# A change to a kernel

A Trainium2 kernel in raw Bass. Each change is traced through the code before it is run; then its result is given, and at the end why.

## The inputs

The reference program's inputs, by name, type and shape:

~~~text
x: float32 [12500, 256]
src: int32 [200000]
dst: int32 [200000]
edge_attr_96: float32 [200000, 96]
L0_gnn_u: float32 [8, 64]
L0_gnn_W1: float32 [608, 1024]
L0_gnn_b1: float32 [1024]
L0_gnn_W2: float32 [1024, 256]
L0_gnn_b2: float32 [256]
L1_gnn_W1: float32 [256, 256]
L1_gnn_att_src1: float32 [4, 64]
L1_gnn_att_dst1: float32 [4, 64]
L1_gnn_b1: float32 [256]
L1_gnn_W2: float32 [256, 256]
L1_gnn_att_src2: float32 [1, 256]
L1_gnn_att_dst2: float32 [1, 256]
L1_gnn_b2: float32 [256]
~~~

## The kernel

This version passes the check below. Parts that the changes do not touch are left out, as marked.

~~~python
import numpy as np
from contextlib import ExitStack, contextmanager
import concourse.bass as bass
from concourse import mybir
F32 = mybir.dt.float32
BF16 = mybir.dt.bfloat16
I32 = mybir.dt.int32
ALU = mybir.AluOpType
ACT = mybir.ActivationFunctionType
AX = mybir.AxisListType
P = 128
XF = 256
EF = 96
# ... lines 14 to 16 left out
TB = 26
SLOTS = TB + 1
# ... lines 19 to 34 left out
    def sem(name):
        used.append(nc.alloc_semaphore(f"{tag}_{name}"))
        return used[-1]
# ... lines 38 to 43 left out
        self.eng, self.sem, self.n = eng, sem, 0
# ... lines 45 to 48 left out
def structure(nc, s, io, dr, keep):
    NT, NP, NI, KT, NB, ET, EP = s.NT, s.NP, s.NI, s.KT, s.NB, s.ET, s.EP
    JB = 14
    with stage(nc, "structure") as (c, sem):
        sb = lambda n, sh, dt=F32: c.enter_context(nc.sbuf_tensor(n, sh, dt))
# ... lines 54 to 64 left out
        rows = sb("rows", [P, 2, JB, P], I32)
# ... lines 66 to 234 left out
def masks(nc, s, dr, keep):
    NI, KT, NB = s.NI, s.KT, s.NB
    with stage(nc, "masks") as (c, sem):
        sb = lambda n, sh, dt=F32: c.enter_context(nc.sbuf_tensor(n, sh, dt))
        D, Nx, S = keep["D"], keep["Nx"], keep["S"]
# ... lines 240 to 251 left out
        both = sb("both", [1, NI])
# ... lines 253 to 256 left out
        pt = [c.enter_context(nc.psum_tensor(f"pt{i}", [P, 4, P], F32)) for i in range(4)]
# ... lines 258 to 327 left out
        def _(pe):
            pe.wait_ge(ready, 1)
            for n, (q, k0, w) in enumerate(groups):
                if n >= 3:
                    pe.wait_ge(evac, n - 2)
                for k in range(k0, k0 + w):
                    mm = pe.transpose(pt[n % 3][:, k - k0, :], (isl, srcf)[q][:, k, :], keep["ident"][:, :])
# ... lines 335 to 367 left out
        self.n, self.par, self.fills = turn * 2 + i, i % 2, turn + i // 2
# ... lines 369 to 379 left out
    step(Batch(turns, 1, s), after=False)
    step(Batch(turns, 2, s), ahead=False, after=False)
    step(Batch(turns, 3, s), chain=False, ahead=False, after=False)
def attention(nc, s, H, keep, dr, table, acc, adt):
    NT, NI, NB = s.NT, s.NI, s.NB
    W = XF + 2 * H
    HT = H * TB
    D = XF // H
    QT = 8
# ... lines 389 to 394 left out
    with stage(nc, f"attention{H}") as (c, sem):
        sb = lambda n, sh, dt=F32: c.enter_context(nc.sbuf_tensor(f"{n}{H}", sh, dt))
        rows = sb("rows_", [P, 2, TB, W])
# ... lines 398 to 412 left out
        R = sb("R_", [1, H, SLOTS])
# ... lines 414 to 420 left out
        pQ = c.enter_context(nc.psum_tensor(f"pQ{H}", [P, QT, P], F32))
        pA = c.enter_context(nc.psum_tensor(f"pA{H}", [P, 512], F32))
        pS = c.enter_context(nc.psum_tensor(f"pS{H}", [P, 512], F32))
        pG = [c.enter_context(nc.psum_tensor(f"pG{i}{H}", [P, 512], F32)) for i in range(4)]
# ... lines 425 to 452 left out
        def near_at(at, kind, q, ahead=True):
# ... lines 454 to 520 left out
        def _(pe):
            def spans(at, q, ahead):
                pe.wait_ge(near_used, near_at(at, "H", q, ahead))
                for k in CHUNKS[q]:
                    mm = pe.matmul(pQ[:, k - q * QT, :], drow[:, at.par, k, :], keep["nrow"][:, :],
                                   start=True, stop=True, skip_group_check=True)
                mm.then_inc(near_ready, 1)
            def spans_T(at, q, first=False):
# ... lines 529 to 535 left out
                for k in range(ks[0], ks[-1] + 1, 4):
                    w = min(4, ks[-1] + 1 - k)
                    mm = pe.matmul(pQ[:, k - q * QT:k - q * QT + w, :].rearrange("p k e -> p (k e)"), keep["nrow"][:, :],
# ... lines 539 to 541 left out
            def destinations(at, tiles, first=False):
                pe.wait_ge(near_used, NQ if first else near_at(at, "T", NQ - 1) + 1)
                for k in range(TB):
                    mm = pe.matmul(pAD[:, k, :, :].rearrange("p m h -> p (m h)"), onehotT[:, k, :],
# ... lines 546 to 552 left out
            def aggregate(at, ks, ahead=True):
                for k in ks:
# ... lines 555 to 562 left out
                    mm = pe.matmul(pG[(k + 2 * at.par) % 4][:, 0:W], onehot[:, k, :], rows[:, at.par, k, :],
# ... lines 564 to 566 left out
            def step(b, first=False, chain=True, ahead=True, after=True):
# ... lines 568 to 600 left out
                pe.matmul(psF, hot[:, 1, :], keep["ones"][0:1, 0:H], start=False, stop=True,
                          skip_group_check=True).then_inc(cols_ready, 1)
# ... lines 603 to 628 left out
        def _(a):
# ... lines 630 to 644 left out
            def weigh(at, ks):
                for k in ks:
                    for h in range(H):
                        part = rows[:, at.par, k, h * D:(h + 1) * D]
                        ins = a.activation(part, part, ACT.Copy, scale=rows[:, at.par, k, XF + h:XF + h + 1])
# ... lines 650 to 686 left out
        def _(v):
            OPS = 12
            def linked(n):
                def done(ins, k):
                    ins.then_inc(vec, 1)
# ... lines 692 to 697 left out
            def scores(at):
# ... lines 699 to 703 left out
                v.scalar_tensor_tensor(out=z[:, :, :], in0=zv, scalar=0.2, in1=zv,
                                       op0=ALU.mult, op1=ALU.max).then_inc(z_ready, 1)
# ... lines 706 to 714 left out
            def carries(at):
# ... lines 716 to 720 left out
                v.tensor_copy(lrow[:, :, 0:1], R[:, :, TB:SLOTS]).then_inc(vec, 1)
# ... lines 722 to 727 left out
                v.tensor_tensor(cd[:, 0, :, :], R[:, :, 0:TB], recs[:, 2, :, 0:TB], ALU.add).then_inc(vec, 1)
# ... lines 729 to 747 left out
            def weight(at):
                v.wait_ge(w_copied, at.n + 1)
                v.tensor_tensor(rows[:, at.par, :, XF + H:W], pW[:, 1, :, :].rearrange("p h t -> p t h"),
                                keep["last"][:, bass.ds(at.n * TB, TB)].unsqueeze(2).to_broadcast([P, TB, H]),
                                ALU.mult).then_inc(max_copied, 1)
            def weigh(at, q):
                part = rows[:, at.par, 4 * q:4 * q + 4, 0:XF].rearrange("p k (h d) -> p k h d", h=H)
                by = pW[:, 0, :, 4 * q:4 * q + 4].rearrange("p h k -> p k h").unsqueeze(3).to_broadcast([P, 4, H, D])
                v.tensor_tensor(part, part, by, ALU.mult).then_inc(weighed_dve, 1)
            def rescale(at, tile):
# ... lines 758 to 760 left out
                v.tensor_tensor(to, to, scale[:, at.par, :].unsqueeze(2).to_broadcast([P, H, D]),
                                ALU.mult).then_inc(rescaled, 1)
                to = acc[:, bass.ds(tile, 1), XF:XF + H].rearrange("p o h -> p (o h)")
                v.tensor_tensor(to, to, scale[:, at.par, :], ALU.mult).then_inc(rescaled, 1)
                v.wait_ge(rescaled, at.n * 2 + 2)
            def add(at, tile, k):
# ... lines 767 to 771 left out
                v.tensor_tensor(to, to, pG[(k + 2 * at.par) % 4][:, 0:W], ALU.add).then_inc(added, 1)
# ... lines 773 to 805 left out
            v.memset(R[:, :, :], -BIG).then_inc(vec, 1)
# ... lines 807 to 819 left out
        self.par = k % 2
        self.slot = k % per
        self.half = turn + k // per
# ... lines 823 to 834 left out
def edge_chains(nc, s, io, dr, keep):
    EW = s.EP // P
    G = next(g for g in range(16, 0, -1) if EW % g == 0)
    NS = s.NT // 2
    HID = io["w1"].shape[1]
    HC = HID // P
    GF = io["u"].shape[1]
    N2 = 2 * P
    XB = 3
    NG = EW // G
    BUFS = 3
    with stage(nc, "edge_chains") as (c, sem):
        sb = lambda n, sh, dt=F32: c.enter_context(nc.sbuf_tensor(n, sh, dt))
# ... lines 848 to 866 left out
        pE = c.enter_context(nc.psum_tensor("pE", [EF, 4, P], F32))
        pC = c.enter_context(nc.psum_tensor("pC", [P, 2, EF], F32))
# ... lines 869 to 883 left out
        pre = sb("pre", [P, 2, HC, N2])
        pB = c.enter_context(nc.psum_tensor("pB", [P, HC], F32))
        pT = c.enter_context(nc.psum_tensor("pT_pre", [P, 2, N2], F32))
        pH = [c.enter_context(nc.psum_tensor(f"pH{i}", [P, 512], F32)) for i in range(4)]
        x_in = [sem(f"x_pre_in{i}") for i in range(XB)]
        pre_out = [sem("pre_out0"), sem("pre_out1")]
        w_in, bias_ready, bias_added = sem("w1h_in"), sem("bias_sum"), sem("bias_added")
        totals, means, roots = sem("totals"), sem("means"), sem("roots_pre")
        rstds, nbs = sem("rstds"), sem("nbs")
        h_ready, t_ready, t_copied = sem("h_pre_ready"), sem("hT_turned"), sem("hT_copied")
# ... lines 894 to 900 left out
        LAST = (NG - 1) % BUFS
# ... lines 902 to 906 left out
        def _(sp):
            sp.dma_start(nat[:, :], io["dst"].rearrange("(p e) -> p e", p=P)).then_inc(nat_in, 16)
            sp.dma_start(nat_prev[:, :], io["dst_prev"].rearrange("(p e) -> p e", p=P)).then_inc(nat_in, 16)
# ... lines 910 to 915 left out
            sp.dma_start(w1h[:, :, :], io["w1"][0:XF, :].rearrange("(k p) n -> p k n", p=P)).then_inc(w_in, 16)
            sp.dma_start(w1u[:, :], io["w1"][XF + 3 * EF:XF + 3 * EF + GF, :]).then_inc(w_in, 16)
            sp.dma_start(b1[:, :], io["b1"].rearrange("(k p) -> p k", p=P), allow_slow_non_contiguous=True).then_inc(w_in, 16)
            sp.dma_start(u0[:, :], io["u"][0:1, :].rearrange("o f -> f o"), allow_slow_non_contiguous=True).then_inc(w_in, 16)
# ... lines 920 to 937 left out
        def _(a):
# ... lines 939 to 961 left out
            def turned_rows(n):
                a.wait_ge(t_ready, n + 1)
                if n >= 2:
                    a.wait_ge(product, HC * (n - 1))
                a.activation(hT[:, n % 2, :, :], pT[:, :, :], ACT.Copy).then_inc(t_copied, 1)
            def evict(n, ks):
                for k in ks:
                    a.wait_ge(product, HC * n + k + 1)
                    if k == 0 and n >= 2:
                        a.wait_ge(pre_out[n % 2], 16 * (n // 2))
                    a.activation(pre[:, n % 2, k, :], pH[k % 4][:, 0:N2], ACT.Identity, bias=b1[:, k:k + 1]).then_inc(evicted, 1)
# ... lines 973 to 979 left out
            for n in range(NS):
# ... lines 981 to 983 left out
                if n + 1 < NS:
                    normal(n + 1)
                evict(n, range(2, HC - 1))
                if n + 1 < NS:
                    turned_rows(n + 1)
                evict(n, range(HC - 1, HC))
                a.wait_ge(evicted, HC * (n + 1))
                a.dma_start(dr["pre"][n, :, :, :], pre[:, n % 2, :, :]).then_inc(pre_out[n % 2], 16)
            for i in range(2):
                a.wait_ge(pre_out[i], 16 * len(range(i, NS, 2)))
        @block.gpsimd
        def _(g):
# ... lines 996 to 1000 left out
            g.indirect_dma_start(out=fix[:, :, :].rearrange("p m f -> p (m f)"), out_offset=None, in_=dr["rows"],
                                 in_offset=bass.IndirectOffsetOnAxis(ap=head_i[:, 0:1], axis=0)).then_inc(fix_in, 16)
            g.wait_ge(fixed, 2)
            g.indirect_dma_start(out=dr["rows"], out_offset=bass.IndirectOffsetOnAxis(ap=head_i[:, 0:1], axis=0),
# ... lines 1005 to 1007 left out
        def _(pe):
            pe.wait_ge(w_in, 16 * 4)
            for k in range(HC):
                mm = pe.matmul(pB[:, k:k + 1], w1u[:, k * P:(k + 1) * P], u0[:, :], start=True, stop=True,
                               skip_group_check=True)
            mm.then_inc(bias_ready, 1)
            def turn(n):
                pe.wait_ge(h_ready, 2 * n + 2)
                if n >= 1:
                    pe.wait_ge(t_copied, n)
                for t in range(2):
                    for i in range(2):
                        mm = pe.transpose(pT[:, i, t * P:(t + 1) * P], hrow[:, n % 2, t, i * P:(i + 1) * P], keep["ident"][:, :])
                mm.then_inc(t_ready, 1)
            def multiply(n, ks):
                if ks[0] == 0:
                    pe.wait_ge(t_copied, n + 1)
                for k in ks:
                    if HC * n + k >= 4:
                        pe.wait_ge(evicted, HC * n + k - 3)
                    for i in range(2):
                        mm = pe.matmul(pH[k % 4][:, 0:N2], w1h[:, i, k * P:(k + 1) * P], hT[:, n % 2, i, :],
                                       start=(i == 0), stop=(i == 1))
                    mm.then_inc(product, 1)
            turn(0)
            for n in range(NS):
                multiply(n, range(0, HC - 2))
                if n + 1 < NS:
                    turn(n + 1)
                multiply(n, range(HC - 2, HC))
            pe.wait_ge(heads, 2)
            for m in range(2):
                pe.matmul(pE[:, m, :], wide[:, m, :], keep["ident"][:, :], start=True, stop=True, skip_group_check=True)
            pe.wait_ge(chained, 2 * EW)
            for m in range(2):
                mm = pe.transpose(pE[:, 2 + m, :], run[:, LAST, G - 1, m, :], keep["ident"][:, :])
            mm.then_inc(turned, 1)
            pe.wait_ge(carried, 3)
            for m in range(2):
                mm = pe.transpose(pC[:, m, :], carryT[:, m, 0:P], keep["ident"][0:EF, 0:EF])
            mm.then_inc(back, 1)
        @block.vector
        def _(v):
# ... lines 1051 to 1056 left out
            v.tensor_scalar(cut[:, :], same[:, :], -1.0, BIG, ALU.add, ALU.mult).then_inc(masked, 1)
            v.wait_ge(masked, 5)
            def scales(n):
# ... lines 1060 to 1065 left out
                v.tensor_tensor(nb[:, q, :], mean[:, q, :], rstd[:, q, :], ALU.mult).then_inc(nbs, 1)
            for e in range(EW):
# ... lines 1068 to 1071 left out
                if k == G // 2 and g % PAIR == 0 and g // PAIR < NS:
# ... lines 1073 to 1077 left out
                for m, (by, op0, op1) in enumerate(((same, ALU.mult, ALU.add), (cut, ALU.add, ALU.max))):
# ... lines 1079 to 1083 left out
            for n in range(-(-NG // PAIR), NS):
                scales(n)
            v.wait_ge(counted, 2)
            v.scalar_tensor_tensor(out=place[:, 1:EW], in0=same[:, 1:EW], scalar=float(EW), in1=count_i[:, 1:EW],
                                   op0=ALU.mult, op1=ALU.add).then_inc(masked, 1)
# ... lines 1089 to 1098 left out
            v.tensor_tensor(whole[:, 0:1], whole[:, 0:1], same[:, 0:1], ALU.mult).then_inc(masked, 1)
            v.wait_ge(masked, 11)
            v.tensor_scalar(whole[:, 1:2], whole[:, 0:1], -1.0, BIG, ALU.add, ALU.mult).then_inc(masked, 1)
            v.wait_ge(masked, 12)
            for m in range(2):
                v.tensor_copy(wide[:, m, :], whole[:, m:m + 1].to_broadcast([P, EF])).then_inc(masked, 1)
# ... lines 1105 to 1113 left out
            v.tensor_tensor_scan(carryT[:, 0, 1:P + 1], flagT[:, 0, :], endT[:, 0, :], carryT[:, 0, 0:1],
                                 ALU.mult, ALU.add).then_inc(carried, 1)
# ... lines 1116 to 1121 left out
            v.scalar_tensor_tensor(out=fix[:, 0, :], in0=carry[:, 0, :], scalar=same[:, 0:1], in1=fix[:, 0, :],
                                   op0=ALU.mult, op1=ALU.add).then_inc(fixed, 1)
# ... lines 1124 to 1126 left out
def project_attention(v, chain, weights, att, tmp, H):
    for k in range(2):
        for m in range(2):
            chain(v.tensor_tensor(tmp[:, :], weights[:, k, 0:XF], att[:, m, :], ALU.mult))
            chain(v.tensor_reduce(weights[:, k, XF + m * H:XF + (m + 1) * H],
                                  tmp[:, :].rearrange("p (h d) -> p h d", h=H), AX.X, ALU.add))
def node_mlp(nc, s, io, dr, keep):
    NT, NS = s.NT, s.NT // 2
    HID = io["w1"].shape[1]
    HC = HID // P
    H = 4
# ... lines 1138 to 1147 stand in the diff
        att = sb("att", [P, 2, XF])
        tmp = sb("tmp_att", [P, XF])
        has = sb("has", [P, NT])
        inv = sb("inv", [P, NT])
        x = sb("x_rows", [P, 2, 2, XF])
# ... lines 1153 to 1162 stand in the diff
        h1T = sb("h1T", [P, 2, N2])
        grow = sb("g_rows", [P, 2, 2, XF + H])
        st = sb("bn_st", [P, 2, 2, 6])
        mv = sb("bn_mv", [P, 2, 2, 2])
        var = sb("var", [P, 2, 2])
# ... lines 1168 to 1176 stand in the diff
        g_out = [sem("g_out0"), sem("g_out1")]
        w_in, vec, idx_ready = sem("w_in"), sem("vec_c"), sem("idx_ready")
        pre_in = [sem("pre_in0"), sem("pre_in1")]
        hid_ready = sem("hid_ready")
        var_ready = [sem("var_ready0"), sem("var_ready1")]
        root_ready = [sem("root_ready0"), sem("root_ready1")]
        nb_ready = [sem("nb_ready0"), sem("nb_ready1")]
        stats = [sem("stats0"), sem("stats1")]
# ... lines 1185 to 1190 stand in the diff
        passed, passed_pe, passed_v = sem("passed_pool"), sem("passed_pe"), sem("passed_vector")
        block = c.enter_context(nc.Block())
        LOOP = 3
        LOOP_END = LOOP + max(0, (NS - 2 - LOOP) // 2) * 2
        xv = io["x"].rearrange("(s t p) f -> s p t f", p=P, t=2)
        x1v = dr["x1"].rearrange("(s t p) f -> s p t f", p=P, t=2)
        gv = dr["table1"].rearrange("(s t p) f -> s p t f", p=P, t=2)
        tile2 = lambda view, n: view[bass.ds(n, 1), :, :, :].rearrange("o p t f -> (o p) t f")
        def all_steps(eng, step, first=-1):
# ... lines 1200 to 1206 stand in the diff
            for m, name in enumerate(("g1_src", "g1_dst")):
                sp.dma_start(att[:, m, :], io[name].rearrange("h d -> (h d)").unsqueeze(0)
                             .to_broadcast([P, XF])).then_inc(w_in, 16)
            def step(at, n):
                if n is None or n + 2 < NS:
                    if n is None or n >= 0:
                        sp.wait_ge(res_ready, at.n + 1)
                    nxt = at.plus(2)
                    if n is None or n + 2 >= 1:
                        sp.dma_start(x[:, nxt.par, :, :], tile2(xv, nxt.n)).then_inc(x_in[nxt.par], 16)
                        if n is None or n + 2 >= 2:
                            sp.wait_ge(m1_added, at.n * KK + (KK + 2))
                        sp.dma_start(pre[:, nxt.par, :, :], tile2(dr["pre"], nxt.n)).then_inc(pre_in[nxt.par], 16)
                prev = at.plus(-1)
                if n is None or n >= 1:
                    sp.wait_ge(x1_ready, prev.n + 2)
                    sp.dma_start(tile2(x1v, prev.n), x1[:, prev.par, :, :]).then_inc(x1_out[prev.par], 16)
                    sp.wait_ge(go_copied, prev.n * 2 + 3)
                    sp.dma_start(tile2(gv, prev.n), grow[:, prev.par, :, :]).then_inc(g_out[prev.par], 16)
            sp.dma_start(x[:, 0, :, :], tile2(xv, 0)).then_inc(x_in[0], 16)
            sp.dma_start(pre[:, 0, :, :], tile2(dr["pre"], 0)).then_inc(pre_in[0], 16)
            all_steps(sp, step)
            for q in (x1_out, g_out):
                sp.wait_ge(q[0], 16 * ((NS + 1) // 2))
                sp.wait_ge(q[1], 16 * (NS // 2))
        @block.gpsimd
        def _(g):
            def step(at, n):
                if n is not None and n >= NS:
                    return
                if n is None or n >= 2:
                    g.wait_ge(feat_ready, at.n - 1)
                g.tensor_copy(idx[:, at.par, :], keep["end_i"][:, bass.ds(at.n * 2, 2)]).then_inc(idx_ready, 1)
                g.wait_ge(idx_ready, at.n + 1)
                g.sem_inc(passed, 1)
                for t in range(2):
                    g.indirect_dma_start(
                        out=agg[:, at.par, t, :], out_offset=None, in_=dr["rows"],
                        in_offset=bass.IndirectOffsetOnAxis(ap=idx[:, at.par, t:t + 1], axis=0),
                    ).then_inc(agg_in[at.par], 16)
# ... lines 1247 to 1270 stand in the diff
                            mm = pe.transpose(pG[:, i * N2 + t * P:i * N2 + (t + 1) * P], h1[:, t, i * P:(i + 1) * P],
                                              keep["ident"][:, :])
# ... lines 1273 to 1300 stand in the diff
            def hidden(at, kk):
                a.wait_ge(m1_added, at.n * KK + (kk + 3))
                pair = hid[:, at.par, 2 * kk:2 * kk + 2, :]
                a.activation(pair, pair, ACT.Relu).then_inc(hid_ready, 1)
            def roots(at, w):
                a.wait_ge(var_ready[w], at.n + 1)
                a.activation(root[:, w, :], var[:, w, :], ACT.Sqrt).then_inc(root_ready[w], 1)
            def normal(at, w, src, dst, done):
                a.wait_ge(nb_ready[w], at.n + 1)
                for t in range(2):
                    a.activation(dst[:, t, :], src[:, t, :], ACT.Relu, bias=nb[:, w, t:t + 1],
                                 scale=rstd[:, w, t:t + 1]).then_inc(done, 1)
            def step(at, n):
                nxt, prev = at.plus(1), at.plus(-1)
                mlp = n is None or 0 <= n < NS
                if n is None or n >= 1:
                    roots(prev, 1)
                if mlp:
                    hidden(at, 0)
                if n is None or n + 1 < NS:
                    roots(nxt, 0)
                if mlp:
                    hidden(at, 1)
                if n is None or n >= 1:
                    normal(prev, 1, x1[:, prev.par, :, :], h1[:, :, :], h1_ready)
                if mlp:
                    hidden(at, 2)
                if n is None or n + 1 < NS:
                    normal(nxt, 0, x[:, nxt.par, :, :], hrow[:, nxt.par, :, :], h_ready)
                if mlp:
                    hidden(at, 3)
            all_steps(a, step)
# ... lines 1333 to 1339 stand in the diff
            chain(v.tensor_scalar(inv[:, :], keep["cnt"][:, :], 1.0, None, ALU.max))
            chain(v.reciprocal(inv[:, :], inv[:, :]))
            chain(v.tensor_tensor(inv[:, :], inv[:, :], has[:, :], ALU.mult))
            def statistics(at, w, src):
                base = at.n * 5
                for t in range(2):
                    v.bn_stats(st[:, w, t, :], src[:, t, :]).then_inc(stats[w], 1)
                v.wait_ge(stats[w], base + 2)
                v.sem_inc(passed_v, 1)
                for t in range(2):
                    v.bn_aggr(mv[:, w, t, :], st[:, w, t, :]).then_inc(stats[w], 1)
                v.wait_ge(stats[w], base + 4)
                v.tensor_scalar(var[:, w, :].unsqueeze(2), mv[:, w, :, 1:2], LN_EPS, None, ALU.add).then_inc(var_ready[w], 1)
            def inverse(at, w):
# ... lines 1354 to 1356 left out
                v.scalar_tensor_tensor(out=nb[:, w, :].unsqueeze(2), in0=mv[:, w, :, 0:1], scalar=-1.0,
                                       in1=rstd[:, w, :].unsqueeze(2), op0=ALU.mult, op1=ALU.mult).then_inc(nb_ready[w], 1)
            def result(at, n):
                if n is None or n >= 2:
                    v.wait_ge(x1_out[at.par], at.half * 16)
                v.wait_ge(m2_ready, at.n + 1)
                v.tensor_tensor(x1[:, at.par, :, :], res[:, at.par, :, :],
                                pM2[:, :].rearrange("p (t f) -> p t f", t=2), ALU.add).then_inc(x1_ready, 1)
                v.wait_ge(x1_ready, at.n + 2)
                statistics(at, 1, x1[:, at.par, :, :])
            def features(at):
                v.wait_ge(agg_in[at.par], at.half * 32 + 32)
                for t in range(2):
# ... lines 1370 to 1384 stand in the diff
                v.wait_ge(summed, at.n + 1)
                v.tensor_tensor(res[:, at.par, :, :], res[:, at.par, :, :],
                                b2[:, :].unsqueeze(1).to_broadcast([P, 2, XF]), ALU.add).then_inc(res_ready, 1)
            def step(at, n):
                nxt, prev = at.plus(1), at.plus(-1)
                back = n is None or n >= 1
                front = n is None or n + 1 < NS
                mlp = n is None or 0 <= n < NS
                if back:
                    result(prev, None if n is None else n - 1)
                if mlp:
                    add_first(at, 0)
                if front:
                    v.wait_ge(x_in[nxt.par], nxt.half * 16 + 16)
                    statistics(nxt, 0, x[:, nxt.par, :, :])
                if back:
                    inverse(prev, 1)
                if mlp:
                    add_first(at, 1)
                if front:
                    inverse(nxt, 0)
                    features(nxt)
                if mlp:
                    add_first(at, 2)
                    add_first(at, 3)
                if back:
                    v.wait_ge(gt_ready, prev.n + 1)
# ... lines 1412 to 1429 stand in the diff
            v.sem_inc(x1_ready, 1)
            v.sem_inc(gt_copied, 1)
            v.sem_inc(go_copied, 1)
            v.sem_inc(m1_added, 2)
            all_steps(v, step)
def open_layer(nc, s, H, keep, adt):
    NT = s.NT
    with stage(nc, f"open_layer{H}") as (c, sem):
        rest = c.enter_context(nc.sbuf_tensor(f"rest{H}", [P, NT, H], F32))
        vec = sem("vec_o")
        block = c.enter_context(nc.Block())
        @block.vector
        def _(v):
# ... lines 1443 to 1445 left out
            chain(v.tensor_tensor(rest[:, :, :], ald, adt[:, :, 0, :], ALU.subtract))
            chain(v.tensor_copy(adt[:, :, 1, :], rest[:, :, :]))
            chain(v.tensor_tensor(rest[:, :, :], rest[:, :, :], adt[:, :, 1, :], ALU.subtract))
            chain(v.tensor_copy(adt[:, :, 2, :], rest[:, :, :]))
def close_layer(nc, s, H, io, dr, keep, acc, last):
    NT = s.NT
    D = XF // H
    WG = XF + 2
    BUFS = 4
    table = dr["table2"] if last else dr["table1"]
    bias_in = io["g2_b"] if last else io["g1_b"]
    with stage(nc, f"close_layer{H}") as (c, sem):
        sb = lambda n, sh, dt=F32: c.enter_context(nc.sbuf_tensor(f"{n}_cl{H}", sh, dt))
        pb = lambda n: c.enter_context(nc.psum_tensor(f"{n}_cl{H}", [P, 512], F32))
# ... lines 1460 to 1477 left out
        grow = sb("grow", [P, BUFS, XF + 1])
        zero = sb("zero", [P, XF + 8])
        wg = sb("wg", [P, 2, WG])
        att = sb("att", [P, 2, XF])
        pT = [pb("pT0"), pb("pT1")]
        pO = [pb("pO0"), pb("pO1")]
        own_in = [sem(f"own_in{i}") for i in range(BUFS)]
        out_done = [sem(f"out_done{i}") for i in range(BUFS)]
        w_in, vec, e_ready, e_done, own_ready = sem("w_in_l"), sem("vec_l"), sem("e_ready"), sem("e_done"), sem("own_ready")
        y_steps, y_ready, elu_ready, cleared, h2_ready = sem("y_steps"), sem("y_ready"), sem("elu_ready"), sem("cleared"), sem("h2_ready")
        own_scaled, mn_ready = sem("own_scaled"), sem("mn_ready")
        t_ready, t_copied, o_ready, o_copied = sem("t_ready_l"), sem("t_copied_l"), sem("o_ready"), sem("o_copied")
        block = c.enter_context(nc.Block())
# ... lines 1491 to 1494 left out
        ov = (io["out"] if last else dr["table2"]).rearrange("(j p) f -> j p f", p=P)
        END = NT if last else NT + 2
        at_tile = lambda view, n: view[bass.ds(n, 1), :, :].rearrange("o p f -> (o p) f")
        @block.sync
        def _(sp):
            sp.dma_start(bias[:, :], bias_in.unsqueeze(0).to_broadcast([P, XF])).then_inc(w_in, 16)
            if not last:
                sp.dma_start(wg[:, :, 0:XF], io["g2_w"].rearrange("(k p) n -> p k n", p=P)).then_inc(w_in, 16)
                for q, name in enumerate(("g2_src", "g2_dst")):
                    sp.dma_start(att[:, q, :], io[name].rearrange("h d -> (h d)").unsqueeze(0)
                                 .to_broadcast([P, XF])).then_inc(w_in, 16)
# ... lines 1506 to 1509 left out
            def step(at, n):
                if last or n is None or n < NT:
                    sp.wait_ge(y_ready, at.n + 1)
                if n is None or n + BUFS < NT:
# ... lines 1514 to 1516 left out
                elif n is None or n >= 2:
                    prev = at.plus(-2)
                    sp.wait_ge(o_copied, prev.n + 1)
                    sp.dma_start(at_tile(ov, prev.n), grow[:, prev.slot, :]).then_inc(out_done[prev.slot], 16)
# ... lines 1521 to 1526 left out
        def _(g):
            def step(at, n):
                if n is not None and n >= NT:
                    return
                loads = 32 if last else 16
                g.wait_ge(own_in[at.slot], at.half * loads + loads)
                if n is None or n >= 2:
                    g.wait_ge(y_ready, at.n - 1)
                g.tensor_tensor(own[:, at.par, :].rearrange("p (h d) -> p h d", h=H),
                                hrow[:, at.slot, :].rearrange("p (h d) -> p h d", h=H),
                                gb[:, bass.ds(at.n, 1), :].rearrange("p o h -> p (o h)").unsqueeze(2)
                                .to_broadcast([P, H, D]), ALU.mult).then_inc(own_scaled, 1)
# ... lines 1539 to 1541 left out
            g.wait_ge(w_in, 16 if last else 64)
# ... lines 1543 to 1545 left out
        def _(pe):
            def step(at, n):
                if n is not None and not 1 <= n <= NT:
# ... lines 1549 to 1551 left out
                for i in range(2):
                    mm = pe.transpose(pT[prev.par][:, i * P:(i + 1) * P], h2[:, prev.par, i * P:(i + 1) * P],
                                      keep["ident"][:, :])
                mm.then_inc(t_ready, 1)
                pe.wait_ge(t_copied, prev.n + 1)
                if n is None or n >= 3:
                    pe.wait_ge(o_copied, prev.n - 1)
                for i in range(2):
                    mm = pe.matmul(pO[prev.par][:, 0:WG], h2T[:, prev.par, i, :], wg[:, i, :], start=(i == 0), stop=(i == 1))
                mm.then_inc(o_ready, 1)
# ... lines 1562 to 1565 left out
        def _(a):
# ... lines 1567 to 1569 left out
            def step(at, n):
                if n is None or n < NT:
# ... lines 1572 to 1574 left out
                    a.activation(acc[:, bass.ds(at.n, 1), :].rearrange("p o w -> p (o w)"), zero[:, :],
                                 ACT.Copy).then_inc(cleared, 1)
                if n is None or n >= 2:
                    prev = at.plus(-2)
                    a.wait_ge(o_ready, prev.n + 1)
                    if n is None or n - 2 >= BUFS:
                        a.wait_ge(out_done[prev.slot], prev.half * 16)
                    for name, col in (("als", XF), ("ald", XF + 1)):
                        a.activation(keep[name][:, bass.ds(prev.n, 1), 0:1].rearrange("p o h -> p (o h)"),
                                     pO[prev.par][:, col:col + 1], ACT.Copy)
                    a.activation(grow[:, prev.slot, :], pO[prev.par][:, 0:XF + 1], ACT.Copy).then_inc(o_copied, 1)
                if n is None or 1 <= n <= NT:
                    prev = at.plus(-1)
                    a.wait_ge(t_ready, prev.n + 1)
                    a.activation(h2T[:, prev.par, :, :].rearrange("p i n -> p (i n)"), pT[prev.par][:, 0:2 * P],
                                 ACT.Copy).then_inc(t_copied, 1)
# ... lines 1591 to 1595 left out
        def _(v):
# ... lines 1597 to 1599 left out
            v.wait_ge(w_in, 16 if last else 64)
# ... lines 1601 to 1620 left out
            def output(at, n):
                def done(ins):
                    ins.then_inc(y_steps, 1)
                    v.wait_ge(y_steps, at.n + 1)
                heads = lambda ap: ap.rearrange("p (h d) -> p h d", h=H)
                if last and (n is None or n >= BUFS):
                    v.wait_ge(out_done[at.slot], at.half * 16)
                sums = acc[:, bass.ds(at.n, 1), 0:XF].rearrange("p o f -> p (o f)")
                part = ga[:, bass.ds(at.n, 1), :].rearrange("p o h -> p (o h)")
                if last:
                    v.wait_ge(own_in[at.slot], at.half * 32 + 32)
# ... lines 1632 to 1652 left out
def setup(nc, s, keep):
    with stage(nc, "setup") as (c, sem):
        diag = c.enter_context(nc.sbuf_tensor("diag", [P, P], I32))
        cols = c.enter_context(nc.sbuf_tensor("cols", [P, P], I32))
# ... lines 1657 to 1659 left out
        def _(g):
            g.iota(diag[:, :], pattern=[[1, P]], base=0, channel_multiplier=-1).then_inc(filled, 1)
            g.iota(cols[:, :], pattern=[[1, P]], base=0, channel_multiplier=0).then_inc(filled, 1)
# ... lines 1663 to 1665 left out
        def _(v):
            v.wait_ge(filled, 3)
            v.tensor_scalar(keep["ident"][:, :], diag[:, :], 0.0, None, ALU.is_equal).then_inc(filled, 1)
            v.tensor_copy(keep["iota"][:, :], cols[:, :]).then_inc(filled, 1)
# ... lines 1670 to 1682 left out
def gnn_layer_then_gat(nc, s, io):
    H1, H2 = io["g1_src"].shape[0], io["g2_src"].shape[0]
    dram = lambda n, sh, dt=F32: nc.dram_tensor(n, sh, dt).ap()
    dr = dict(tab=dram("tab_d", [s.NI, TABW]), drow=dram("drow_d", [5, s.NI, P], BF16), src=dram("src_d", [P, s.NL], I32), jrow=dram("jrow_d", [1, s.NL], I32), ends=dram("ends_d", [3, s.NI]),
              rows=dram("rows_d", [s.EP, 2 * EF]), pre=dram("pre_d", [s.NT // 2, P, io["w1"].shape[1] // P, 2 * P]), x1=dram("x1_d", [s.NP, XF]),
              table1=dram("table1_d", [s.NP, XF + H1]), table2=dram("table2_d", [s.NP, XF + H2]))
    with ExitStack() as c:
        sb = lambda n, sh, dt=F32: c.enter_context(nc.sbuf_tensor(n, sh, dt))
        keep = dict(ident=sb("k_ident", [P, P]), iota=sb("k_iota", [P, P], BF16), ones=sb("k_ones", [P, 16]),
# ... lines 1692 to 1695 left out
                    items_in=c.enter_context(nc.semaphore("items_in")))
# ... lines 1697 to 1708 left out
        for layer, H in ((1, H1), (2, H2)):
# ... lines 1710 to 1717 left out
def kernel(**inputs):
# ... lines 1719 to 1734 left out
    io = {n: nc.dram_tensor(f"in_{n}", a.shape, mybir.dt.from_np(a.dtype), kind="ExternalInput").ap()
          for n, a in arrays.items()}
    io["out"] = nc.dram_tensor("out_x", (s.NP, XF), F32, kind="ExternalOutput").ap()
# ... lines 1738 to 1740 left out
~~~

## The check

Each version is built for the chip and then run in the instruction-level simulator with its race detector on. The run must end, and the outputs must be finite and agree with the reference within bounds. A version can fail by a data race, a semaphore race, a deadlock, NaN or inf, wrong values, a read of memory that it has not written, or a refusal by the build. The simulator fills memory that was never written with NaN and refuses most reads of bytes that still belong to an earlier tile. The race detector takes semaphore waits and drains, with what follows from them, as order. Queue order serves between TensorE's matmuls and transposes, except in the row-tile case below; on another engine it does not order a compute instruction's write after an earlier compute instruction's read, whatever the distance. It also counts as data races, when nothing orders them, two engines on one PSUM bank and 32-partition quadrant, reads included; two matmuls from different row tiles of one tiling mode into one bank and quadrant; and two Pool instructions in which different Q7 cores both read or both write the same 16 partitions, the cores being counted from each operand's start partition. A wait on an engine's compute instruction covers its earlier compute instructions. Most reads of SBUF or PSUM bytes last written under another tensor's name are refused, padding included.

## Change 1, to the kernel above

~~~diff
--- before.py
+++ after.py
@@ -1138,10 +1138,12 @@
     WG = XF + 2 * H
     N2 = 2 * P
     KK = HC // 2
+    R = 3 * EF - 2 * P
     with stage(nc, "node_mlp") as (c, sem):
         sb = lambda n, sh, dt=F32: c.enter_context(nc.sbuf_tensor(n, sh, dt))
         pb = lambda n: c.enter_context(nc.psum_tensor(n, [P, 512], F32))
-        w1e = sb("w1e", [EF, 3, HID])
+        w1e = sb("w1e", [P, 2, HID])
+        w1r = sb("w1r", [P, HC // 4, P])
         w2 = sb("w2", [P, HC, XF])
         b2 = sb("b2", [P, XF])
         wg = sb("wg", [P, 2, WG])
@@ -1153,10 +1155,10 @@
         agg = sb("agg_rows", [P, 2, 2, 2 * EF])
         idx = sb("idx_agg", [P, 2, 2], I32)
         hrow = sb("h_rows", [P, 2, 2, XF])
-        feat = sb("feat", [P, 2, 2, 3 * EF])
+        feat = sb("feat", [P, 2, 2, 3 * P])
         res = sb("res", [P, 2, 2, XF])
         pre = sb("pre_in", [P, 2, HC, N2])
-        fT = sb("fT", [EF, 2, 3, N2])
+        fT = sb("fT", [P, 2, 3, N2])
         hid = sb("hid", [P, 2, HC, N2])
         x1 = sb("x1_rows", [P, 2, 2, XF])
         h1 = sb("h1_rows", [P, 2, XF])
@@ -1168,9 +1170,9 @@
         root = sb("root", [P, 2, 2])
         rstd = sb("rstd", [P, 2, 2])
         nb = sb("nb", [P, 2, 2])
-        pF0, pF1, pM2, pG = pb("pF0"), pb("pF1"), pb("pM2"), pb("pG_")
-        pGo = [pb("pGo0"), pb("pGo1")]
-        pM1 = [pb("pM1a"), pb("pM1b")]
+        pF0, pM2, pG, pGo = pb("pF0"), pb("pM2"), pb("pG_"), pb("pGo")
+        pF1 = pG
+        pM1 = c.enter_context(nc.psum_tensor("pM1", [P, 4, 512], F32))
         x_in = [sem("x_in0"), sem("x_in1")]
         agg_in = [sem("agg_in0"), sem("agg_in1")]
         x1_out = [sem("x1_out0"), sem("x1_out1")]
@@ -1185,6 +1187,7 @@
         summed = sem("summed_c")
         h_ready, h1_ready, feat_ready, res_ready = sem("h_ready"), sem("h1_ready"), sem("feat_ready"), sem("res_ready")
         t_ready, t_copied, m1_ready, m1_added = sem("t_ready"), sem("t_copied"), sem("m1_ready"), sem("m1_added")
+        rest_ready = sem("rest_ready")
         projected = sem("projected")
         m2_ready, x1_ready, gt_ready, gt_copied = sem("m2_ready"), sem("x1_ready"), sem("gt_ready"), sem("gt_copied")
         go_ready, go_copied = sem("go_ready"), sem("go_copied")
@@ -1200,7 +1203,10 @@
             steps(eng, first, LOOP, LOOP_END, NS + 1, step)
         @block.sync
         def _(sp):
-            sp.dma_start(w1e[:, :, :], io["w1"][XF:XF + 3 * EF, :].rearrange("(k p) n -> p k n", p=EF)).then_inc(w_in, 16)
+            sp.dma_start(w1e[:, :, :], io["w1"][XF:XF + 2 * P, :].rearrange("(k p) n -> p k n", p=P)).then_inc(w_in, 16)
+            rest = io["w1"][XF + 2 * P:XF + 3 * EF, :].rearrange("r (q g n) -> g r q n", g=4, n=P)
+            for g in range(4):
+                sp.dma_start(w1r[g * R:(g + 1) * R, :, :], rest[g]).then_inc(w_in, 16)
             sp.dma_start(w2[:, :, :], io["w2"].rearrange("(k p) n -> p k n", p=P)).then_inc(w_in, 16)
             sp.dma_start(b2[:, :], io["b2"].unsqueeze(0).to_broadcast([P, XF])).then_inc(w_in, 16)
             sp.dma_start(wg[:, :, 0:XF], io["g1_w"].rearrange("(k p) n -> p k n", p=P)).then_inc(w_in, 16)
@@ -1247,24 +1253,31 @@
             all_steps(g, step, first=0)
         @block.tensor
         def _(pe):
-            pe.wait_ge(w_in, 16 * 6)
+            pe.wait_ge(w_in, 16 * 10)
             pe.wait_ge(projected, 1)
             def step(at, n):
                 nxt, prev = at.plus(1), at.plus(-1)
                 mlp = n is None or 0 <= n < NS
                 if mlp:
                     pe.wait_ge(t_copied, at.n + 2)
-                    for kk in range(KK):
-                        pe.wait_ge(m1_added, at.n * KK + (kk + 1))
-                        for h in range(2):
-                            cols = slice((2 * kk + h) * P, (2 * kk + h + 1) * P)
-                            for i in range(3):
-                                mm = pe.matmul(pM1[kk % 2][:, h * N2:(h + 1) * N2], w1e[:, i, cols], fT[:, at.par, i, :],
-                                               start=(i == 0), stop=(i == 2), skip_group_check=True)
-                        mm.then_inc(m1_ready, 1)
+                    for q in range(HC // 4):
+                        if n != 0 or q:
+                            pe.wait_ge(m1_added, at.n * KK + 2 * q)
+                        half = slice(q * N2, (q + 1) * N2)
+                        for g in range(4):
+                            rows = slice(g * R, (g + 1) * R)
+                            pe.matmul(pM1[:, g, half], w1r[rows, q, :], fT[rows, at.par, 2, :],
+                                      start=True, stop=False, skip_group_check=True)
+                        for g in range(4):
+                            k = 4 * q + g
+                            for i in range(2):
+                                mm = pe.matmul(pM1[:, g, half], w1e[:, i, k * P:(k + 1) * P], fT[:, at.par, i, :],
+                                               start=False, stop=(i == 1), skip_group_check=True)
+                            if g % 2:
+                                mm.then_inc(m1_ready, 1)
                 if n is None or n >= 1:
                     pe.wait_ge(h1_ready, prev.n * 2 + 2)
-                    pe.wait_ge(gt_copied, prev.n + 1)
+                    pe.wait_ge(t_copied, at.n + 2)
                     pe.sem_inc(passed_pe, 1)
                     for t in range(2):
                         for i in range(2):
@@ -1273,28 +1286,33 @@
                     mm.then_inc(gt_ready, 1)
                 if n is None or n + 1 < NS:
                     pe.wait_ge(feat_ready, nxt.n + 1)
-                    pe.wait_ge(t_copied, nxt.n + 1)
                     pe.sem_inc(passed_pe, 1)
                     for t in range(2):
-                        for i in range(3):
-                            out = (pF0, pF0, pF1)[i][0:EF, (i % 2) * N2 + t * P:(i % 2) * N2 + (t + 1) * P]
-                            mm = pe.transpose(out, feat[:, nxt.par, t, i * EF:(i + 1) * EF], keep["ident"][:, :])
+                        for i in range(2):
+                            mm = pe.transpose(pF0[:, i * N2 + t * P:i * N2 + (t + 1) * P],
+                                              feat[:, nxt.par, t, i * P:(i + 1) * P], keep["ident"][:, :])
                     mm.then_inc(t_ready, 1)
                 if n is None or n >= 1:
                     pe.wait_ge(gt_copied, prev.n + 2)
-                    pe.wait_ge(go_copied, prev.n * 2 + 1)
+                if n is None or n + 1 < NS:
                     for t in range(2):
-                        for i in range(2):
-                            mm = pe.matmul(pGo[t][:, 0:WG], h1T[:, i, t * P:(t + 1) * P], wg[:, i, :], start=(i == 0), stop=(i == 1))
-                        mm.then_inc(go_ready, 1)
+                        mm = pe.transpose(pF1[:, t * P:(t + 1) * P], feat[:, nxt.par, t, 2 * P:3 * P], keep["ident"][:, :])
+                    mm.then_inc(rest_ready, 1)
                 if mlp:
                     pe.wait_ge(hid_ready, at.n * KK + KK)
                     pe.wait_ge(x1_ready, at.n + 1)
-                    for t in range(2):
+                for t in range(2):
+                    if n is None or n >= 1:
+                        pe.wait_ge(go_copied, prev.n * 2 + (t + 1))
+                        for i in range(2):
+                            mm = pe.matmul(pGo[:, 0:WG], h1T[:, i, t * P:(t + 1) * P], wg[:, i, :], start=(i == 0), stop=(i == 1))
+                        mm.then_inc(go_ready, 1)
+                    if mlp:
                         for k in range(HC):
                             mm = pe.matmul(pM2[:, t * XF:(t + 1) * XF], hid[:, at.par, k, t * P:(t + 1) * P], w2[:, k, :],
                                            start=(k == 0), stop=(k == HC - 1), skip_group_check=True)
-                    mm.then_inc(m2_ready, 1)
+                        if t:
+                            mm.then_inc(m2_ready, 1)
             all_steps(pe, step)
         @block.scalar
         def _(a):
@@ -1333,7 +1351,7 @@
         @block.vector
         def _(v):
             chain = Chain(v, vec)
-            v.wait_ge(w_in, 16 * 6)
+            v.wait_ge(w_in, 16 * 10)
             project_attention(v, chain, wg, att, tmp, H)
             v.sem_inc(projected, 1)
             chain(v.tensor_scalar(has[:, :], keep["cnt"][:, :], 1.0, None, ALU.min))
@@ -1370,15 +1388,19 @@
                     j = at.n * 2 + t
                     v.tensor_scalar(feat[:, at.par, t, 0:2 * EF], agg[:, at.par, t, :],
                                     has[:, bass.ds(j, 1)], None, ALU.mult)
-                    ins = v.tensor_scalar(feat[:, at.par, t, 2 * EF:3 * EF], agg[:, at.par, t, 0:EF],
+                    v.tensor_scalar(feat[:, at.par, t, 2 * EF:2 * P], agg[:, at.par, t, 0:EF - R],
+                                    inv[:, bass.ds(j, 1)], None, ALU.mult)
+                    ins = v.tensor_scalar(feat[:, at.par, t, 2 * P:3 * P].rearrange("p (g r) -> p g r", g=4),
+                                          agg[:, at.par, t, EF - R:EF].unsqueeze(1).to_broadcast([P, 4, R]),
                                           inv[:, bass.ds(j, 1)], None, ALU.mult)
                 ins.then_inc(feat_ready, 1)
             def add_first(at, kk):
                 if kk == 0:
                     v.wait_ge(pre_in[at.par], at.half * 16 + 16)
                 v.wait_ge(m1_ready, at.n * KK + (kk + 1))
-                v.tensor_tensor(hid[:, at.par, 2 * kk:2 * kk + 2, :].rearrange("p k n -> p (k n)"), pM1[kk % 2][:, :],
-                                pre[:, at.par, 2 * kk:2 * kk + 2, :].rearrange("p k n -> p (k n)"), ALU.add).then_inc(m1_added, 1)
+                b0, half = 2 * (kk % 2), kk // 2 * N2
+                v.tensor_tensor(hid[:, at.par, 2 * kk:2 * kk + 2, :], pM1[:, b0:b0 + 2, half:half + N2],
+                                pre[:, at.par, 2 * kk:2 * kk + 2, :], ALU.add).then_inc(m1_added, 1)
             def residual(at):
                 v.wait_ge(h_ready, at.n * 2 + 2)
                 v.tensor_tensor(res[:, at.par, :, :], x[:, at.par, :, :], hrow[:, at.par, :, :], ALU.add).then_inc(summed, 1)
@@ -1412,18 +1434,19 @@
                     v.tensor_copy(h1T[:, :, :].rearrange("p i n -> p (i n)"), pG[:, :]).then_inc(gt_copied, 1)
                 if front:
                     v.wait_ge(t_ready, nxt.n + 1)
-                    v.tensor_copy(fT[:, nxt.par, 0:2, :].rearrange("p i n -> p (i n)"), pF0[0:EF, :])
-                    v.tensor_copy(fT[:, nxt.par, 2, :], pF1[0:EF, 0:N2]).then_inc(t_copied, 1)
+                    v.tensor_copy(fT[:, nxt.par, 0:2, :].rearrange("p i n -> p (i n)"), pF0[:, :])
+                    v.wait_ge(rest_ready, nxt.n + 1)
+                    v.tensor_copy(fT[:, nxt.par, 2, :], pF1[:, 0:N2]).then_inc(t_copied, 1)
                 if back:
                     for t in range(2):
                         v.wait_ge(go_ready, prev.n * 2 + (t + 1))
                         if t == 0 and (n is None or n >= 3):
                             v.wait_ge(g_out[prev.par], prev.half * 16)
                         v.tensor_copy(keep["ald"][:, bass.ds(prev.n * 2 + t, 1), :].rearrange("p o h -> p (o h)"),
-                                      pGo[t][:, XF + H:WG])
+                                      pGo[:, XF + H:WG])
                         v.tensor_copy(keep["als"][:, bass.ds(prev.n * 2 + t, 1), :].rearrange("p o h -> p (o h)"),
-                                      pGo[t][:, XF:XF + H])
-                        v.tensor_copy(grow[:, prev.par, t, :], pGo[t][:, 0:XF + H]).then_inc(go_copied, 1)
+                                      pGo[:, XF:XF + H])
+                        v.tensor_copy(grow[:, prev.par, t, :], pGo[:, 0:XF + H]).then_inc(go_copied, 1)
                 if front:
                     residual(nxt)
             v.sem_inc(t_copied, 1)
~~~

### Trace

**Step 1. Inventory, in diff order.**
- `R = 3*96 - 256 = 32`. `w1e` becomes [128, 2, HID]; `w1r` [128, HC//4, 128] is new.
- `feat` rows grow from 288 to 384 floats; `fT` grows to 128 partitions.
- PSUM: `pF0, pM2, pG, pGo` are one bank each, `pF1 = pG`, and `pM1` is [P, 4, 512].
- Semaphore `rest_ready` is new.
- Sync: one `w1e` load and four `w1r` loads.
- PE: `w_in` threshold goes from 96 to 160. The first product is split into row tiles, and its `m1_added` wait changes. The wait before the `pG` transposes changes from `gt_copied` to `t_copied`. `fT` transposes are split, and `pGo` becomes a single bank interleaved with `pM2`.
- DVE: `w_in` threshold, `features` writes, `add_first` reads of `pM1`, the `fT` copy in two parts, and `pGo` reads.

**Step 2. Weights and space.** The adds run kk = 0..3, so KK = 4, HC = 8 and HID = 1024. `rest[g]` has shape [32, 2, 128] and lands in `w1r[32g:32g+32]`, which matches. Loads on `w_in` are w1e 1, w1r 4, w2 1, b2 1, wg 1, att 2: ten in all, or 160. Both waits ask for `16 * 10`, so they agree. PSUM is 4 + 4 = 8 banks, which is exactly the memory. In SBUF, `w1e` falls from 12 KiB to 8 KiB, `w1r` adds 1 KiB, `feat` adds 1.5 KiB, and `fT` keeps its bytes per partition: a net decrease.

**Step 3. `features`.** Columns 0:192 come from `agg` times `has`. Columns 192:256 come from `agg[0:64]` times `inv`. Columns 256:384 are four copies of `agg[64:96]` times `inv`. All 384 columns are written before `feat_ready`, which is attached to the last instruction. After the transpose, `fT[32g:32g+32, par, 2]` holds features 256..287 in every row group, matching `w1r`. No unwritten byte is read, and the arithmetic is right.

**Step 4. Row tiles within PE.** The K = 32 matmuls start at partitions 0, 32, 64 and 96, all legal row positions. Row tile g writes only bank g, so no two row tiles meet in one bank. The K = 128 matmuls then accumulate into bank g; they belong to another tiling mode, and PE queue order serves. Each `start=True` clears the bits of its whole bank, as the Trainium skill's PSUM page states. When q = 1 opens bank g, the q = 0 group there already has its last matmul issued, so no partial sum is overwritten.

**Step 5. PE against DVE on `pM1`.** Chunk k = 4q + g is in bank g, columns q*256 onward. DVE reads `pM1[:, b0:b0 + 2, half:half + N2]`: kk = 0 reads banks 0-1 half 0, kk = 1 banks 2-3 half 0, kk = 2 banks 0-1 half 1, kk = 3 banks 2-3 half 1.

Does PE hold back half 1 until DVE has finished with half 0 of the same bank? The guard is `pe.wait_ge(m1_added, at.n * KK + 2 * q)`. The semaphore starts with `v.sem_inc(m1_added, 2)`, so its value is 2 + completed adds.
- n = 0, q = 0: no wait.
- n = 0, q = 1: wait for 2, which the initial increment alone satisfies, with zero adds done.
- n = 3, q = 1: wait for 14, meaning 12 adds, which are the adds of steps 0..2 and none of step 3.

Add 0 of step n waits only for `m1_ready >= 4n + 1`, raised after g = 1 of q = 0. PE then issues g = 2, 3, passes the wait for q = 1 and writes bank 0, columns 256:512. DVE may be reading bank 0, columns 0:256 at that time. There is no other path: `hid_ready` is awaited only later in the step, and `t_copied >= n + 2` was met before q = 0. Add 0 and the q = 1 matmuls on banks 0 and 1 are unordered, and likewise add 1 on banks 2 and 3. The guard protects addresses only, while the PSUM page makes bank × quadrant the unit, with disjoint columns still colliding. This is met already in step 0.

Half 0 at step n + 1 is safe: `hid_ready >= 4n + 4` in step n follows all four adds.

**Step 6. `pG` shared with `pF1`.** Step n writes turned `h1` into `pG` after `t_copied >= n + 2`, the copy of tile n made in step n - 1. It then waits `gt_copied >= prev.n + 2` before writing `pF1`. DVE reads `pF1` after `rest_ready >= nxt.n + 1`. For n = 1: `t_copied` 3, `gt_copied` 2 (1 initial + 1), `rest_ready` 3. The reuse is ordered in the middle.

What of the last trip? The `back` work for tile NS - 1 needs n = NS, so that trip exists; the Pool body returns early for it. There the new `pe.wait_ge(t_copied, at.n + 2)` asks for NS + 2. Increments are `v.sem_inc(t_copied, 1)` plus one per front copy, tiles 0..NS-1, so NS + 1 at most. The removed wait on `nxt.n + 1` stood under `n + 1 < NS`; the new one stands under `n >= 1` only. PE would stop there for ever, before `gt_ready`, and DVE with it. This is a second fault, reached at the end of the stage.

**Step 7. `pF0`, `pGo`, `pM2`.** `pF0` for tile n + 1 is written after `t_copied >= n + 2`, taken earlier in the step for `mlp`; in step -1 it is fresh. In `pGo`, t = 0 waits `go_copied >= 2*prev.n + 1` and t = 1 waits one more, with one initial increment: each use follows the previous copy. DVE's `go_copied` increment rides on the last of its three reads, which covers the earlier two. `pM2` waits `x1_ready >= n + 1`, the result of tile n - 1. DVE reaches its `pGo` copies without needing `m2_ready` of the same step, so the interleaving adds no cycle.

**Step 8. Weighing.** Two faults stand. The bank conflict on `pM1` occurs at step 0 and in every step with `mlp`; no semaphore orders it, so a detector working from waits should see it whatever the timing. The unreachable `t_copied` wait is certain but lies at trip NS, after many conflicting accesses. The forecast is a data race reported first, with the hang as the alternative.

Verdict before the run: it fails with a data race (chance of passing: 3 in 100).

### Result

The version failed with a data race.

~~~text
PsumBankConflict: PSUM bank conflict (core 0): DVE READ(pM1) and the earlier PE WRITE(pM1) both use PSUM bank 4, partitions 0-31, and nothing orders them: the earlier instruction is PE instruction #1072 and engine DVE is only synchronized with PE instructions through #1062.
Prior Instruction I-11914 :  PE Matmult out=[dt.float32@pM1_set+256:[[2048, 128], [1, 256]]] in=[dt.float32@fT_set+256:[[1536, 128], [1, 256]], dt.float32@w1e_set+1536:[[2048, 128], [1, 128]]] start_tensor_calc=False stop_tensor_calc=True tile_size=(128, 128) tile_position=(0, 0) 
Current Instruction I-12626 : DVE TensorTensor wait:S[node_mlp_m1_ready]>=1 out=[dt.float32@hid_set:[[4096, 128], [1, 512]]] in=[dt.float32@pM1_set:[[2048, 128], [512, 2], [1, 256]], dt.float32@pre_in_set:[[4096, 128], [1, 512]]] op=AluOpType.add  update:S[node_mlp_m1_added]++1
~~~

## Trying a fix

Step 5 found this fault: PE #1072 writes `pM1_set+256`, bank 0 of `pM1` (q = 1, g = 0), while DVE's add 0, synchronized only through #1062, reads that bank. The `m1_added` threshold lacks the two initial counts. Step 6's unreachable `t_copied` wait is mended too.

~~~diff
--- before.py
+++ after.py
@@ -1263,5 +1263,5 @@
                     for q in range(HC // 4):
                         if n != 0 or q:
-                            pe.wait_ge(m1_added, at.n * KK + 2 * q)
+                            pe.wait_ge(m1_added, at.n * KK + 2 * q + 2)
                         half = slice(q * N2, (q + 1) * N2)
                         for g in range(4):
@@ -1278,5 +1278,5 @@
                 if n is None or n >= 1:
                     pe.wait_ge(h1_ready, prev.n * 2 + 2)
-                    pe.wait_ge(t_copied, at.n + 2)
+                    pe.wait_ge(t_copied, prev.n + 2)
                     pe.sem_inc(passed_pe, 1)
                     for t in range(2):
~~~

At q = 1 the threshold becomes 4n + 4, so adds 0 and 1 are done before any half-1 write. Both need only q = 0 products, so no cycle appears. At trip NS `prev.n + 2` is NS + 1, the last count `t_copied` reaches; earlier trips already awaited n + 2. Remaining risk: a fault hidden in left-out lines, or a bank or accumulation rule between the K = 32 and K = 128 matmuls. Chance of passing: 88 in 100.

The patched version passed the check.

The run confirms that both edits together pass; it was not run on a chip. It cures the race and gives up the overlap of q = 1 products with adds 0 and 1. Banks 0-1 needed only add 0, so this over-orders slightly. "Both need only q = 0 products" is false: add 1 also follows `inverse(prev, 1)` and `statistics(nxt, 0, ...)` on DVE. The `t_copied` edit was not tested alone.

## Why change 1 failed

The deciding rule, stated by the check and the Trainium skill's PSUM page, is that bank and quadrant count, not columns. Before the change, `pM1[kk % 2]` was refilled behind `pe.wait_ge(m1_added, at.n * KK + (kk + 1))`; with two initial counts, that meant the add two back, the bank's last reader, was done.

A chip is exposed too: per the PSUM page, overlapping accesses raise `PSUM_COLLISION` and return wrong data. Whether they overlap in time was not run.

The trace in hindsight. Step 5 decided it, naming the pair and the wait for 2 that the initial increment meets. Its words that add 0 "waits only for `m1_ready >= 4n + 1`" are too narrow: add 0 also waits for `pre_in` and follows `result(prev, ...)` on DVE. Neither orders it against the q = 1 matmuls of its own step, so the conclusion stands.

Step 6's hang was never run alone, and it leans on left-out lines of the step driver, though `NS + 1` and the sync waits support a trip n = NS. The patched version asks there for `prev.n + 2`, which is NS + 1. That wait adds nothing: `t_copied` >= NS + 1 was already taken at n = NS - 1. The patched version keeps the row tiles, the shared `pG` and the single `pGo`, so its pass supports steps 4, 6 and 7 on those for the checker only.

To carry over. When one PSUM bank holds parts that different engines use at different times, check that a chain of waits, with thresholds counted beyond any initial increment, orders every two accesses by different engines to that bank and quadrant, whatever their columns.
